# A change to a kernel

A Trainium2 kernel in raw Bass. Each change is traced through the code before it is run; then its result is given, and at the end why.

## The inputs

From the reference program:

~~~python
kernel_name = 'mk_xattn_ffn_d1_seqx_r2_62bb82'
~~~

The reference program's inputs, by name, type and shape:

~~~text
x: float32 [2, 2048, 512]
ctx_1024: float32 [2, 128, 512]
L0_xattn_Wq: float32 [512, 512]
L0_xattn_Wkv: float32 [512, 1024]
L0_ffn_w_gate: float32 [1536, 512]
L0_ffn_w_up: float32 [1536, 512]
L0_ffn_w_down: float32 [512, 1536]
~~~

## The kernel

This version passes the check below. Parts that the changes do not touch are left out, as marked.

~~~python
from contextlib import ExitStack
import concourse.bass as bass
from concourse import mybir
P = 128
B, S, D = 2, 2048, 512
KV = 128
I = 1536
T = B * S
EPS = 1e-5
QMAX = 32767.0
TINY = 1e-12
BLK = 32
# ... lines 13 to 15 left out
OC = I // P
UPG = OC // 2
# ... lines 18 to 20 left out
NBLK = OC * D // BLK
# ... lines 22 to 27 left out
W_BANK = (0, 1, 2, 3, 4, 5, 6, 2, 3, 4, 5, 6)
W_ORDER = (2, 3, 0, 1, 7, 8, 4, 5, 6, 9, 10, 11)
W_EARLY = 2
W_LAST = 9
# ... lines 32 to 34 left out
def low_count(c):
    return W_ORDER.index(c) + 1
# ... lines 37 to 73 left out
    after, part_of, part_after, ring = {}, {t: 28 + t for t in range(4)}, {}, []
# ... lines 75 to 94 left out
def need(eng, sem, value):
    if isinstance(value, int) and value <= 0:
        return
    eng.wait_ge(sem, value)
def build(nc, x, ctx_in, wq_in, wkv_in, wg_in, wu_in, wd_in, out):
# ... lines 100 to 108 left out
    with ExitStack() as stack:
        def sem(name):
            return stack.enter_context(nc.semaphore(name))
        big = stack.enter_context(nc.sbuf_tensor("big", [P, 51200], F32))
# ... lines 113 to 129 left out
        wd_prep = part(HT0 + 2048, 6144).bitcast(F16).rearrange("p (l c n) -> p l c n", l=2, c=OC)
# ... lines 131 to 139 left out
        WD = part(U0, 6144).bitcast(F16).rearrange("p (l c n) -> p l c n", l=2, c=OC)
# ... lines 141 to 238 left out
        wt_mm, wt_hi, wt_lo, wd_st = sem("wt_mm"), sem("wt_hi"), sem("wt_lo"), sem("wd_st")
# ... lines 240 to 242 left out
        col_max, col_all = sem("col_max"), sem("col_all")
        xinv_d, hq_d, hhi_d, hlo_d = sem("xinv_d"), sem("hq_d"), sem("hhi_d"), sem("hlo_d")
        g_mm, g_ev, g_mx = sem("g_mm"), sem("g_ev"), sem("g_mx")
        g_st = [sem("g_st0"), sem("g_st1")]
        u_mm, u_ev, u_mx = sem("u_mm"), sem("u_ev"), sem("u_mx")
        u_st = [sem("u_st0"), sem("u_st1")]
        sign_ev = sem("sign_ev")
        sign_st = [sem("sign_st0"), sem("sign_st1")]
        g_ld = [sem(f"g_ld{j}") for j in range(N_LD)]
        ginv_d, qact_d, qdve_d, abs_d, sig_d, r_d, a_mx = (sem(n) for n in ("ginv_d", "qact_d", "qdve_d", "abs_d",
                                                                         "sig_d", "r_d", "a_mx"))
        p_st = [sem(f"p_st{k}") for k in range(4)]
        p_ld = [sem(f"p_ld{k}") for k in range(4)]
        sinv_d, bact_d, bdve_d = sem("sinv_d"), sem("bact_d"), sem("bdve_d")
        uinv_d, ra_d, o_mx = sem("uinv_d"), sem("ra_d"), sem("o_mx")
        c_ld = [sem(f"c_ld{x}") for x in range(8)]
        sign_ld = [sem(f"sign_ld{s}") for s in range(3)]
        us_d, hold_st, held_last = sem("us_d"), sem("hold_st"), sem("held_last")
        sgn_ld = [sem(f"sgn_ld{s}") for s in range(4)]
        sgn_d, pr_d, ph_d = sem("sgn_d"), sem("pr_d"), sem("ph_d")
        d1_mm, d1_ev, d1_use = sem("d1_mm"), sem("d1_ev"), sem("d1_use")
        d1_st = sem("d1_st")
        d1_ld = [sem("d1_ld0"), sem("d1_ld1")]
        last_ld = sem("last_ld")
        it_ld = [sem(f"it_ld{s}") for s in range(RING)]
        uq_d, oq_d, ohi_d, olo_d = sem("uq_d"), sem("oq_d"), sem("ohi_d"), sem("olo_d")
        so_d, rho_d = sem("so_d"), sem("rho_d")
        dn_mm, sn_mm, first_mm, fin_d = sem("dn_mm"), sem("sn_mm"), sem("first_mm"), sem("fin_d")
        x2_ld = [sem("x2_ld0"), sem("x2_ld1")]
        out_st = [sem("out_st0"), sem("out_st1")]
        block = stack.enter_context(nc.Block())
        def batch(g):
            return g // GPB
        def steps(n):
            return range((3 * n + 1) // 2, (3 * n + 4) // 2)
        def signs_given(n):
            m = n - B_UNIT - 2
            return 0 if m < 0 else min(2 * m if m <= 6 else 12 + 3 * (m - 6), NS)
        def held(n):
            return (p_st + [hold_st, held_last])[n - STAY]
        def held_stored(eng, n):
            eng.wait_ge(held(n), 16 if n >= STAY + 4 else 16 * (PARKED // 4) + 16)
        def h_turned(eng, g):
            eng.wait_ge((wd_turned, wu_turned)[g % 2], 16 * TI * ((g + 1) // 2))
        def slot_free(eng, c):
            eng.wait_ge(o_mx, c + 1)
            if c % 2 == 0:
                eng.wait_ge(ph_d, c // 2 + 1)
        def d1_stored(eng, m):
            eng.wait_ge(d1_st, 16 * m + 16)
        @block.sync
        def _(sp):
            sp.dma_start(ctx_sb, ctx_in.rearrange("b s d -> s b d")).then_inc(ctx_ld, 16)
            sp.dma_start(wq, wq_in.rearrange("(k p) n -> p k n", p=P)).then_inc(wq_ld, 16)
            sp.dma_start(wkv[:, :, 0:D], wkv_in.rearrange("(k p) n -> p k n", p=P)[:, :, 0:D]).then_inc(wk_ld, 16)
            sp.dma_start(wkv[:, :, D:2 * D], wkv_in.rearrange("(k p) n -> p k n", p=P)[:, :, D:2 * D]).then_inc(wv_ld, 16)
            for g in range(NG):
                sp.dma_start(X[:, g].rearrange("p i d -> p (i d)"), x_v[g // GPB, g % GPB]).then_inc(x_ld[g], 16)
                if 1 <= g < 3:
                    g = g - 1
                    c = slice(g * OC // 2, (g + 1) * OC // 2)
                    sp.dma_start(WN.rearrange("p (c d) -> p c d", c=OC)[:, c],
                                 wg_in.rearrange("(c p) d -> p c d", p=P)[:, c]).then_inc(wg_ld[g], 16)
            with nc.sync.Fori(0, NG) as g:
                sp.wait_ge(x2_d_s, TI * g + TI)
                sp.dma_start(x2_d[g], X[:, g].rearrange("p i d -> p (i d)")).then_inc(x2_st, 16)
            def turn_up_weights(l, k):
                sp.dma_start(WU[:, l, k].rearrange("p (c o) -> p c o", c=OC), W_NAT[:, l, k * I:(k + 1) * I],
                             transpose=True).then_inc(wu_turned, 16)
            def turn_down_weights(l, h):
                sp.dma_start(wd_prep[:, l, :, h * P:(h + 1) * P], W_NAT[:, l, h * I:(h + 1) * I],
                             transpose=True).then_inc(wd_turned, 16)
            def turn_half(u):
                g = u // 2 + 1
                turned = hx[:, g % 2].rearrange("p (k i t) -> p k i t", k=KC, i=TI)
                if u % 2 == 0:
                    sp.wait_ge(hq_d, KC + g)
                    need(sp, hlo_d, KC + g - 2 if g > 2 else 0)
                for i in range(u % 2 * 2, u % 2 * 2 + 2):
                    sp.dma_start(turned[:, :, i], hq[:, g % 2, i * D:(i + 1) * D],
# ... lines 323 to 329 stand in the diff
                    if g == 4 and n >= 2:
                        turn_up_weights(0, n - 2)
                        turn_up_weights(1, n - 2)
                    if g == 6 and 2 <= n:
                        sp.wait_ge(wt_lo, 2 * OC + 3 * n - 3)
                        turn_down_weights(0, n - 2)
                        turn_down_weights(1, n - 2)
                    sp.wait_ge(g_ev, g * UPG + n + 1)
                    sp.dma_start(gate_d[g * UPG + n], gate_out[:, n % 2]).then_inc(g_st[n % 2], 16)
                    sp.wait_ge(sign_ev, g * UPG + n + 1)
                    sp.dma_start(sign_d[g * UPG + n], (sign_early if g < 3 else sign_late)[:, n % 2]).then_inc(sign_st[n % 2], 16)
                    if g * UPG + n < 2 * (NG - 1):
                        turn_half(g * UPG + n)
            for g in range(4):
                park_gate(g)
            sp.wait_ge(wt_lo, 2 * OC)
            sp.dma_start(WN.rearrange("p (h n) -> p h n", h=KC),
                         wd_in.rearrange("(h p) n -> p h n", p=P)).then_inc(wn_ld[2], 16)
            for g in range(4, NG - 1):
                park_gate(g)
            sp.wait_ge(wd_turned, 16 * (2 * KC + H_EVEN))
            sp.dma_start(wd_d, wd_prep.rearrange("p l c n -> p (l c n)")).then_inc(wd_st, 16)
            def fetch_gate(i):
                need(sp, g_ld[(i - 6) % N_LD], 16 * ((i - 6) // N_LD))
                sp.dma_start(place(i), gate_d[tile_of(i)]).then_inc(g_ld[(i - 6) % N_LD], 16)
            def park_sign(n):
                sp.wait_ge(sign_ev, n + 1)
                sp.dma_start(sign_d[n], sign_late[:, n % 2]).then_inc(sign_st[n % 2], 16)
            for s in range(2):
                sp.wait_ge(g_st[s], 16 * STAY // 2)
            for i in range(6, 9):
                fetch_gate(i)
            for n in range(STAY, STAY + 3):
                park_sign(n)
            sp.wait_ge(wd_st, 16)
            for i in range(9, 12):
                fetch_gate(i)
            park_sign(STAY + 3)
            for i in range(12, 15):
                fetch_gate(i)
            for n in range(STAY + 4, NU):
                park_sign(n)
            sp.wait_ge(g_mx, STAY)
            fetch_gate(15)
            sp.wait_ge(g_mm, NU)
            for i in range(17, KEPT):
                fetch_gate(i)
            for s in range(2):
                sp.wait_ge(sign_st[s], 16 * NU // 2)
            fetch_gate(16)
            def refill(i):
                x = BENCH[i - KEPT]
                later = [j for j in range(i + 1, NU) if j >= KEPT and BENCH[j - KEPT] == x]
                if later:
                    sp.wait_ge(p_st[(i - KEPT) % 4], 16 * ((i - KEPT) // 4) + 16)
                    fetch_gate(later[0])
            def first_gates(n):
                for i in range(KEPT, NU):
                    x = BENCH[i - KEPT]
                    if x not in BENCH[:i - KEPT] and n == (30 if x == 8 else UPG * (x // 2 + 1) + 1):
                        sp.wait_ge(u_mm, UPG * (x // 2 + 1))
                        fetch_gate(i)
            def park_product(i):
                sp.wait_ge(a_mx, i + 1)
                k = i - KEPT
                need(sp, p_st[k % 4], 16 * (k // 4))
                sp.dma_start(prod_d[k], place(i)).then_inc(p_st[k % 4], 16)
            def park_up(n):
                sp.wait_ge(u_ev, n + 1)
                sp.dma_start(up_d[n], up_place(n)).then_inc(held(n) if n >= STAY else u_st[n % 2], 16)
            def fetch_product(k):
                x = BACK[k]
                if k == 0 or 10 <= k < 12:
                    sp.wait_ge(u_mm, UPG * (x // 2 + 1))
                else:
                    q = TURN.index(KEPT + BACK.index(x)) if x in BACK[:k] else TURN.index(KEPT + max(
                        j for j in range(len(BENCH)) if BENCH[j] == x))
                    sp.wait_ge((bact_d, bdve_d)[q % 2], q // 2 + 1)
                sp.wait_ge(p_st[k % 4], 16 * (k // 4) + 16)
                need(sp, p_ld[k % 4], 16 * (k // 4))
# ... lines 410 to 454 left out
            wd_v = wd_d.rearrange("p (l c n) -> p l c n", l=2, c=OC)
# ... lines 456 to 608 left out
        def _(pe):
# ... lines 610 to 653 left out
                need(pe, xt_ev, n - 1)
                for k in range(KC):
                    mm = turn(ps[:, n % 2, k * P:(k + 1) * P], X[:, n // TI, n % TI, k * P:(k + 1) * P])
                mm.then_inc(xt_mm, 1)
            def scores(n):
                g, i = n // TI, n % TI
                if i == 0:
                    need(pe, exp_d, TI * (g - 1))
                pe.wait_ge(xt_ev, n + 1)
                for k in range(KC):
                    mm = nc.tensor.matmul(ps[:, 2 + g % 2, i * P:(i + 1) * P], xTs[:, n % 2, k], M[:, k, batch(g)],
                                          start=(k == 0), stop=(k == KC - 1))
                mm.then_inc(sc_mm, 1)
            def turn_p(g):
                need(pe, pt_ev, g)
                for i in range(TI):
                    pe.wait_ge(exp_d, TI * g + i + 1)
                    mm = turn(ps[:, 4, i * P:(i + 1) * P], Pe[:, i])
                mm.then_inc(pt_mm, 1)
            def attend(n):
                pe.wait_ge(pt_ev, n // TI + 1)
                need(pe, x2_d_s, n - 1)
                mm = nc.tensor.matmul(ps[:, 5 + n % 2], PTs[:, n // TI % 2, n % TI], V[:, batch(n // TI)],
                                      start=True, stop=True)
                mm.then_inc(av_mm, 1)
            def turn_h(n):
                need(pe, ht_ev, n)
                pe.wait_ge(h2_d, n + 1)
                for k in range(KC):
                    mm = turn(ps[:, 7, k * P:(k + 1) * P], H[:, 0, n, k * P:(k + 1) * P])
                mm.then_inc(ht_mm, 1)
            def turn_weights(c):
                bank = W_BANK[c]
                pe.wait_ge(w_deq, (2 * c + 4) // 3)
                if bank == 4 and c < 5:
                    pe.wait_ge(pt_ev, NG)
                if bank > 4 and c < 7:
                    pe.wait_ge(x2_d_s, NT + bank - 6)
                if bank in W_BANK[:c]:
                    pe.wait_ge(wt_lo, low_count(W_BANK.index(bank)))
                for k in range(KC):
                    mm = turn(ps[:, bank, k * P:(k + 1) * P], WN[:, c * D + k * P:c * D + (k + 1) * P])
                mm.then_inc(wt_mm, 1)
            turn_x(0)
            pe.wait_ge(pro_ev, 12)
            for n in range(W_SLOT + W_LAST):
                if n + 1 < NT:
                    turn_x(n + 1)
                if n % TI == 2 and TI <= n < NT + TI:
                    turn_p(n // TI - 1)
                if n < NT:
                    scores(n)
                if PV_LAG <= n < NT + PV_LAG:
                    attend(n - PV_LAG)
                if W_SLOT <= n < W_SLOT + W_LAST:
                    if n == W_SLOT:
                        pe.wait_ge(xt_ev, NT)
                        pe.wait_ge(exp_d, NT)
                    turn_weights(n - W_SLOT)
                if H_LAG <= n < TI + H_LAG:
                    turn_h(n - H_LAG)
            def keep_warm(count, square, width, bank):
                for _ in range(count):
                    nc.tensor.matmul(ps[0:width, bank, 0:width], square, square, start=True, stop=True)
            keep_warm(4, ident, P, 7)
            pe.wait_ge(col_max, 2)
            nc.tensor.transpose(ps[0:1, 7, 0:P], col["hmx"], ident).then_inc(ht_mm, 1)
            pe.wait_ge(ht_ev, TI + 1)
            nc.tensor.transpose(col["hall"], h_row, ident[0:1, 0:1]).then_inc(col_all, 1)
            def unit(w, g, n, done):
                for j in range(2):
                    o = (2 * n + j) * P
                    for k in range(KC):
                        if done is g_mm and isinstance(g, int) and g + n + j == 0:
                            pe.wait_ge(hlo_d, k + 1)
                        for a, b in ((0, 0), (1, 0), (0, 1)):
                            mm = nc.tensor.matmul(ps[:, 2 * (n % 2) + j], w[:, a, k, o:o + P], XT[:, g, b, k],
                                                  start=(k == 0 and a + b == 0), stop=(k == KC - 1 and b == 1))
                mm.then_inc(done, 1)
            def product(w, g, mm_sem, ev_sem):
# ... lines 734 to 743 stand in the diff
                product(WG, g, g_mm, g_ev)
            gate(0)
            with nc.tensor.Fori(1, NG) as g:
                gate(g)
            pe.wait_ge(wu_turned, 16 * (2 * KC + H_ODD))
            def raise_unit(g, n):
                b = 2 * ((n + 2) % 4)
                for j in range(2):
                    o = (2 * (n % UPG) + j) * P
                    for k in range(KC):
                        for a, c in ((0, 0), (1, 0), (0, 1)):
                            mm = nc.tensor.matmul(ps[:, b + j], WU[:, a, k, o:o + P], XT[:, g, c, k],
                                                  start=(k == 0 and a + c == 0), stop=(k == KC - 1 and c == 1))
                mm.then_inc(u_mm, 1)
            for n in range(2 * UPG):
                if 2 <= n < 4:
                    pe.wait_ge(g_ev, NU - 4 + n + 1)
                need(pe, u_ev, n - 3)
                raise_unit(n // UPG, n)
            with nc.tensor.Fori(1, NG // 2) as t:
                for n in range(2 * UPG):
                    pe.wait_ge(u_ev, 2 * UPG * t + n - 3)
                    raise_unit(2 * t + n // UPG, n)
            def first_pass(j):
                b0 = 4 * (j % 2)
                need(pe, d1_ev, 2 * j - 2)
                for n in range(UPG):
                    t = UPG * j + n
                    if j == 0:
                        pe.wait_ge(wd_ld[n], 16)
                    pe.wait_ge(ph_d, t + 1)
                    for i in range(TI):
                        for c in range(2):
                            for b in range(2):
                                mm = nc.tensor.matmul(ps[:, b0 + i], halves[:, PART[t], c * 512 + i * P:c * 512 + i * P + P],
                                                      WD[:, b, 2 * n + c], start=(n == 0 and c + b == 0),
                                                      stop=(n == UPG - 1 and c + b == 2))
                        if n == UPG - 1 and i % 2:
                            mm.then_inc(d1_mm, 1)
            def down_whole(j):
                need(pe, fin_d, 4 * j - 2)
                if j == 0:
                    pe.wait_ge(d1_ev, 6)
                for n in range(UPG):
                    q = UPG * j + n
                    pe.wait_ge(ohi_d, q + 1)
                    pe.wait_ge(olo_d, q + 1)
                    for i in range(TI):
                        for c in range(2):
                            at = slice(c * 512 + i * P, c * 512 + i * P + P)
                            for a, b in ((0, 0), (0, 1), (1, 0)):
                                o = Qf[:, HALF[whole(q)], at] if a else hi_place(q)[:, at]
                                mm = nc.tensor.matmul(ps[:, i], o, WD[:, b, 2 * n + c], start=(n == 0 and c + a + b == 0),
                                                      stop=(n == UPG - 1 and c + a == 2))
                        if n == UPG - 1 and i % 2:
                            mm.then_inc(dn_mm, 1)
                    if q == 0:
                        mm.then_inc(first_mm, 1)
            def down_split(j):
                need(pe, fin_d, 4 * j)
                if j == 0:
                    pe.wait_ge(d1_ev, 2 * len(SPLIT))
                if j + 1 == len(SPLIT):
                    pe.wait_ge(rho_d, NS)
                    for i in range(TI):
                        for n in range(UPG):
                            for c in range(2):
                                at = slice(c * 512 + i * P, c * 512 + i * P + P)
                                mm = nc.tensor.matmul(ps[:, 4 + i], halves[:, PART[UPG * j + n], at], WD[:, 0, 2 * n + c],
                                                      start=(n == 0 and c == 0), stop=(n == UPG - 1 and c == 1))
                        mm.then_inc(sn_mm, 1)
                    return
                for n in range(UPG):
                    t = UPG * j + n
                    pe.wait_ge(rho_d, t + 1)
                    for i in range(TI):
                        for c in range(2):
                            at = slice(c * 512 + i * P, c * 512 + i * P + P)
                            mm = nc.tensor.matmul(ps[:, 4 + i], halves[:, PART[t], at], WD[:, 0, 2 * n + c],
                                                  start=(n == 0 and c == 0), stop=(n == UPG - 1 and c == 1))
# ... lines 824 to 834 left out
        def _(act):
# ... lines 836 to 878 left out
                                     bias=negm[:, n:n + 1]).then_inc(late_d, 1)
            def scale_late(n):
                act.wait_ge(rs2_d, NG)
                act.wait_ge(late_d, TI)
                act.wait_ge(hcol_d, NT // 2 + 2)
                nc.scalar.activation(H[:, NG - 1, n % TI], H[:, NG - 1, n % TI], ACT.Copy,
                                     scale=rs2[:, n:n + 1]).then_inc(late_d, 1)
            def take_hT(n):
                act.wait_ge(ht_mm, n + 1)
                t = n * P
                copy(first_h[:, :, t:t + P], ps[:, 7].rearrange("p (k t) -> p k t", k=KC)).then_inc(ht_ev, 1)
            def weights_hi(c, bank):
                act.wait_ge(wt_mm, c + 1)
                copy(WG[:, 0, :, c * P:(c + 1) * P], ps[:, bank].rearrange("p (k o) -> p k o", k=KC)).then_inc(wt_hi, 1)
            def natural_hi(m, c):
                if c == 0:
                    act.wait_ge(w_deq, 8 + 8 * m)
                    if m == 2:
                        act.wait_ge(wu_turned, 16 * (2 * KC + H_ODD))
                    else:
                        act.wait_ge(hq_d, KC + NG - 1)
                copy(natural(0, m, c), WN[:, c * D:(c + 1) * D].rearrange("p (k o) -> p k o", k=KC)).then_inc(wt_hi, 1)
            take_xT(0)
            for n in range(W_SLOT + W_LAST + 1):
                if n + 1 < NT:
                    take_xT(n + 1)
                if H_LAG < n <= TI + H_LAG:
                    take_hT(n - H_LAG - 1)
                if n % TI == 1 and TI <= n < NT + TI:
                    for i in (2, 3):
                        exps(n - 1 - TI + i)
                if X2_LAG < n <= NT + X2_LAG:
                    spread(n - X2_LAG - 1)
                    for i in LATE_AT.get(n, ()):
                        centre(NT - TI + i)
                if W_SLOT < n <= W_SLOT + W_LAST:
                    weights_hi(n - W_SLOT - 1, W_BANK[n - W_SLOT - 1])
                if n % TI == 0 and TI <= n < NT + TI:
                    for i in (0, 1):
                        exps(n - TI + i)
                if n % TI == 2 and TI <= n < NT + TI:
                    take_pT(n // TI - 1)
            act.wait_ge(xinv_d, 1)
            for k in range(KC):
                nc.scalar.activation(hq[:, 0, k * 512:(k + 1) * 512], first_h[:, k], ACT.Copy,
                                     scale=col["xinv"]).then_inc(hq_d, 1)
            def h_int(g):
                if g == 2:
                    act.wait_ge(hlo_d, KC)
                if g > 2:
                    h_turned(act, g - 2)
                if g + 1 == NG:
                    act.wait_ge(late_d, 2 * TI)
                nc.scalar.activation(hq[:, g % 2], H[:, g].rearrange("p i d -> p (i d)"), ACT.Copy,
                                     scale=col["xinv"]).then_inc(hq_d, 1)
            h_int(1)
            for n in range(NT - TI, NT):
                scale_late(n)
            def take_gate(g, turned=None):
                for n in range(UPG):
                    kept = isinstance(g, int) and g * UPG + n >= STAY
                    dst = shelf[:, SHELF[n]] if kept else gate_out[:, n % 2]
                    act.wait_ge(g_mm, g * UPG + n + 1)
                    if not kept:
                        need(act, g_mx, g * UPG + n - 1)
                    elif n == 0:
                        act.wait_ge(wd_turned, 16 * (2 * KC + H_EVEN))
                    if not kept and not (isinstance(g, int) and g == 0 and n < 2):
                        act.wait_ge(g_st[n % 2], 16 * (g * (UPG // 2) + n // 2))
                    copy(dst, ps[:, 2 * (n % 2):2 * (n % 2) + 2].rearrange("p b w -> p (b w)")).then_inc(g_ev, 1)
                    u = g * UPG + n if isinstance(g, int) else NU
                    if u % 2 and u < 2 * NG - 3:
                        h_int((u + 3) // 2)
                    if turned is not None:
                        for c in (range(2 * n, 2 * n + 2) if turned == 1 else range(3 * n, min(3 * n + 3, OC))):
                            natural_hi(turned, c)
                    act.wait_ge(g_ev, g * UPG + n + 1)
                    if not (isinstance(g, int) and g == 0 and n < 2):
                        act.wait_ge(sign_st[n % 2], 16 * (g * (UPG // 2) + n // 2))
                    early = u < 3 * UPG
# ... lines 959 to 966 stand in the diff
            take_gate(3, 1)
            with nc.scalar.Fori(4, 6) as g:
                take_gate(g)
            take_gate(6, 2)
            take_gate(7)
            def take_up(n):
                b = 2 * ((n + 2) % 4)
                act.wait_ge(u_mm, n + 1)
                if n < STAY:
                    need(act, u_mx, n - 1)
                    need(act, u_st[n % 2], 8 * (n - n % 2))
                else:
                    q = TURN.index(KEPT + BACK.index(HOLD[n - STAY]))
                    act.wait_ge((bact_d, bdve_d)[q % 2], q // 2 + 1)
                copy(up_place(n), ps[:, b:b + 2].rearrange("p b w -> p (b w)")).then_inc(u_ev, 1)
            def gate_ready(i):
                if i >= 6:
                    act.wait_ge(g_ld[(i - 6) % N_LD], 16 * ((i - 6) // N_LD) + 16)
            def gate_int(i):
                gate_ready(i)
                need(act, sig_d, i - 1)
                nc.scalar.activation(g_int[:, i % 2], place(i), ACT.Copy, scale=col["ginv"]).then_inc(qact_d, 1)
            def gate_abs(i):
                gate_ready(i)
                need(act, a_mx, i - 1)
                nc.scalar.activation(g_abs[:, i % 2], place(i), ACT.Abs, scale=col["ginv"]).then_inc(abs_d, 1)
            def sigmoid(i):
                if i % 3 == 0:
                    act.wait_ge(qact_d, i // 3 + 1)
                else:
                    act.wait_ge(qdve_d, 2 * (i // 3) + i % 3)
                act.wait_ge(abs_d, i + 1)
                nc.scalar.activation(place(i), g_int[:, i % 2], ACT.Sigmoid, scale=col["gsc"]).then_inc(sig_d, 1)
            def settle(q):
                i = TURN[q]
                if KEPT <= i < KEPT + PARKED:
                    act.wait_ge(p_ld[(i - KEPT) % 4], 16 * ((i - KEPT) // 4) + 16)
                if q >= 2:
                    d = TURN.index((q - 2) // 2)
                    act.wait_ge((bact_d, bdve_d)[d % 2], d // 2 + 1)
                nc.scalar.activation(Q[:, half_of(q)], turned_from(i), ACT.Copy, scale=col["sinv"]).then_inc(bact_d, 1)
            act.wait_ge(ginv_d, 1)
            for n in range(NU):
                if n < A_UNITS:
                    for i in steps(n):
                        if i % 3 == 0:
                            gate_int(i)
                        gate_abs(i)
                        sigmoid(i)
                if n == B_UNIT:
                    act.wait_ge(sinv_d, 1)
                if B_UNIT <= n < B_UNIT + 8:
                    for q in range(6 * (n - B_UNIT), 6 * (n - B_UNIT) + 6, 2):
                        settle(q)
                take_up(n)
            act.wait_ge(uinv_d, 1)
            for s in range(2):
                act.wait_ge(u_st[s], 16 * STAY // 2)
            def up_int(c):
                if c in LOADS:
                    l = LOADS.index(c)
                    act.wait_ge(c_ld[l % 8], 16 * (l // 8) + 16)
                need(act, o_mx, c - 3)
                nc.scalar.activation(r_int[:, c % 4], seat(c), ACT.Abs if c % 2 else ACT.Copy,
                                     scale=col["uinv"]).then_inc(ra_d, 1)
            def product_hi(t):
                act.wait_ge(pr_d, t + 1)
                if t in PART_AFTER:
                    slot_free(act, PART_AFTER[t])
                nc.scalar.activation(halves[:, PART[t]], seat(2 * t), ACT.Copy, scale=D1_SCALE).then_inc(ph_d, 1)
            def take_d1(m):
                act.wait_ge(d1_mm, m + 1)
                if m:
                    d1_stored(act, m - 1)
                b = 4 * (m // 2 % 2) + 2 * (m % 2)
                copy(d1_stage(m), ps[:, b:b + 2].rearrange("p b w -> p (b w)")).then_inc(d1_ev, 1)
                act.wait_ge(d1_ev, m + 1)
                nc.scalar.dma_start(d1_d[m // 2, m % 2], d1_stage(m)).then_inc(d1_st, 16)
            up_int(0)
            for t in range(NS):
# ... lines 1047 to 1079 left out
        def _(dve):
# ... lines 1081 to 1168 left out
            def weights_lo(c):
                dve.wait_ge(wt_hi, c + 1)
                hi, lo = (WG[:, l, :, c * P:(c + 1) * P] for l in range(2))
                nc.vector.tensor_tensor(lo, ps[:, W_BANK[c]].rearrange("p (k o) -> p k o", k=KC), hi,
                                        ALU.subtract).then_inc(wt_lo, 1)
            def natural_lo(m, c):
                dve.wait_ge(wt_hi, m * OC + c + 1)
                if m == 2 and c == 0:
                    dve.wait_ge(wu_turned, 16 * (2 * KC + H_ODD))
                nc.vector.tensor_tensor(natural(1, m, c), WN[:, c * D:(c + 1) * D].rearrange("p (k o) -> p k o", k=KC),
                                        natural(0, m, c), ALU.subtract).then_inc(wt_lo, 1)
            dve.wait_ge(pro_ev, 6)
            linked(nc.vector.tensor_reduce(wmean, wqT, AX.X, ALU.add))
            scalar2(wmean, wmean, -1.0 / D, 1.0)
            for m in range(KC):
                last = nc.vector.tensor_scalar(wqT[:, m], wqT[:, m], wmean[:, m:m + 1], None, ALU.add)
            last.then_inc(pro_c, 1)
            for g in range(2):
                for i in range(TI):
                    stats1(TI * g + i)
                var1(g)
                linked(block_max(g, 2, wg_ld[g]))
            for n in range(NT + H_LAG + 2):
                if n % TI == 0 and TI <= n < NT + TI:
                    score_max(n // TI - 1)
                if X2_LAG <= n < NT + X2_LAG:
                    residual(n - X2_LAG)
                if n + 2 * TI < NT:
                    stats1(n + 2 * TI)
                    if n % TI == TI - 1:
                        var1(n // TI + 2)
                if X2_LAG <= n < NT + X2_LAG:
                    mean2(n - X2_LAG)
                if n % TI == 1 and X2_LAG + TI < n <= NT + X2_LAG + 1:
                    var2((n - 1 - X2_LAG) // TI - 1)
                if n == 0:
                    block_scales(0)
                if n == 1:
                    common_scale(0, 0)
                if W_SLOT + 4 <= n < W_SLOT + 4 + W_EARLY:
                    weights_lo(W_ORDER[n - W_SLOT - 4])
                for i in LATE_AT.get(n - 1, ()):
                    h_max(NT - TI + i)
                if H_LAG + 1 < n <= NT - 3 * TI + H_LAG + 1:
                    h_max(n - H_LAG - 2)
                if n in PAIR_AT:
                    h_max(PAIR_AT[n])
            def quant_scale(scale, inv, tmp, rec, whole, factor):
                scalar2(col[tmp], col[whole], factor, 1.0 / QMAX)
                scalar2(col[scale], col[tmp], TINY, None, ALU.max, ALU.bypass)
                linked(nc.vector.reciprocal(col[rec], col[scale]))
                return nc.vector.tensor_scalar(col[inv], col[rec], factor, None, ALU.mult)
            dve.wait_ge(hcol_d, NT // 2 + 2)
            dve.wait_ge(rs2_d, NG)
            linked(nc.vector.tensor_tensor(hcol[:, NT // 2 - 2:], hcol[:, NT // 2 - 2:], rs2[:, NT - TI:], ALU.mult))
            nc.vector.tensor_reduce(col["hmx"], hcol, AX.X, ALU.max).then_inc(col_max, 1)
            dve.wait_ge(ht_mm, TI + 1)
            linked(nc.vector.tensor_reduce(col["fin"][0:1], ps[0:1, 7, 0:P], AX.X, ALU.max))
            nc.vector.tensor_copy(h_row, col["fin"][0:1].to_broadcast([1, P])).then_inc(ht_ev, 1)
            for c in W_ORDER[W_EARLY:W_EARLY + 2]:
                weights_lo(c)
            dve.wait_ge(col_all, 2)
            quant_scale("xs", "xinv", "gt", "grc", "hall", 1.0).then_inc(xinv_d, 1)
            dve.wait_ge(x2_st, 16 * NG)
            for k in range(KC):
                src, hi, lo = hq[:, 0, k * 512:(k + 1) * 512], XT[:, 0, 0, k], XT[:, 0, 1, k]
                dve.wait_ge(hq_d, k + 1)
                nc.vector.tensor_copy(hi, src).then_inc(hhi_d, 1)
                dve.wait_ge(hhi_d, k + 1)
                nc.vector.tensor_tensor(lo, src, hi, ALU.subtract).then_inc(hlo_d, 1)
            for c in W_ORDER[W_EARLY + 2:W_LAST]:
                weights_lo(c)
            def split_h(g):
                hi, lo = (XT[:, g, l].rearrange("p k t -> p (k t)") for l in range(2))
                h_turned(dve, g)
                nc.vector.tensor_copy(hi, hx[:, g % 2]).then_inc(hhi_d, 1)
                dve.wait_ge(hhi_d, g + KC)
                nc.vector.tensor_tensor(lo, hx[:, g % 2], hi, ALU.subtract).then_inc(hlo_d, 1)
            scalar2(col["fg"], col["xs"], col["pw0"], 1.0)
            def gate_max(g, turned=None, units=range(UPG)):
                for n in units:
                    dve.wait_ge(g_ev, g * UPG + n + 1)
                    kept = isinstance(g, int) and g * UPG + n >= STAY
# ... lines 1252 to 1259 stand in the diff
                        for c in (range(2 * n, 2 * n + 2) if turned == 1 else range(3 * n, min(3 * n + 3, OC))):
                            natural_lo(turned, c)
            gate_max(0)
            gate_max(1, units=range(2))
            linked(block_max(0, 1, wn_ld[1]))
            block_scales(1)
            common_scale(1, 2)
            gate_max(1, units=range(2, UPG))
            gate_max(2)
            gate_max(3, 1)
            gate_max(4, units=range(2))
            linked(block_max(0, 1, wn_ld[2]))
            block_scales(2)
            common_scale(2, 3)
            gate_max(4, units=range(2, UPG))
            gate_max(5)
            gate_max(6, 2)
            gate_max(7)
            dve.wait_ge(g_mx, NU)
            nc.vector.tensor_reduce(col["gmx"], gcol, AX.X, ALU.max).then_inc(col_max, 1)
            dve.wait_ge(col_all, 5)
            quant_scale("gsc", "ginv", "gt", "grc", "gall", col["fg"]).then_inc(ginv_d, 1)
            scalar2(col["fu"], col["xs"], col["pw1"], 1.0)
            def up_max(n):
                dve.wait_ge(u_ev, n + 1)
                nc.vector.tensor_reduce(ucol[:, n:n + 1], up_place(n), AX.X, ALU.max,
                                        apply_absolute_value=True).then_inc(u_mx, 1)
            def gate_int(i):
                if i >= 6:
                    dve.wait_ge(g_ld[(i - 6) % N_LD], 16 * ((i - 6) // N_LD) + 16)
                need(dve, sig_d, i - 1)
                nc.vector.tensor_scalar(g_int[:, i % 2], place(i), col["ginv"], None, ALU.mult).then_inc(qdve_d, 1)
            def sig_int(i):
                dve.wait_ge(sig_d, i + 1)
                need(dve, a_mx, i - 1)
                nc.vector.tensor_scalar(s_int[:, i % 2], place(i), 65536.0, 65535.0, ALU.mult, ALU.min).then_inc(r_d, 1)
            def gate_product(i):
                dve.wait_ge(abs_d, i + 1)
                dve.wait_ge(r_d, i + 1)
                s = i % 2
                nc.vector.tensor_tensor_reduce(place(i), g_abs[:, s], s_int[:, s], 1.0, scol[:, s:s + 1],
                                               ALU.mult, ALU.max, scol[:, s:s + 1]).then_inc(a_mx, 1)
            def settle(q):
                i = TURN[q]
                if KEPT <= i < KEPT + PARKED:
                    dve.wait_ge(p_ld[(i - KEPT) % 4], 16 * ((i - KEPT) // 4) + 16)
                if q >= 2:
                    d = TURN.index((q - 2) // 2)
                    dve.wait_ge((bact_d, bdve_d)[d % 2], d // 2 + 1)
                nc.vector.tensor_scalar(Q[:, half_of(q)], turned_from(i), col["sinv"], None, ALU.mult).then_inc(bdve_d, 1)
            def give_sign(t):
                h = HALF[split(t)]
                q = TURN.index((split(t) + 6) % NU)
                dve.wait_ge((bact_d, bdve_d)[q % 2], q // 2 + 1)
                dve.wait_ge(sgn_ld[t % 4], 16 * (t // 4) + 16)
                nc.vector.tensor_tensor(Q[:, h], Q[:, h], sgn_in[:, t % 4], ALU.mult).then_inc(sgn_d, 1)
            dve.wait_ge(ginv_d, 1)
            for n in range(NU):
                if n < A_UNITS:
                    for i in steps(n):
                        if (i + 1) % 3 and i + 1 < NU:
                            gate_int(i + 1)
                        sig_int(i)
                        gate_product(i)
                if n == B_UNIT:
                    dve.wait_ge(a_mx, NU)
                    nc.vector.tensor_reduce(col["smx"], scol, AX.X, ALU.max).then_inc(col_max, 1)
                    scalar2(col["su"], col["gsc"], 1.0 / 65536.0, 1.0)
                    dve.wait_ge(col_all, 6)
                    quant_scale("ssc", "sinv", "st", "src", "sall", col["su"]).then_inc(sinv_d, 1)
                    dve.wait_ge(sinv_d, 1)
                if B_UNIT <= n < B_UNIT + 8:
                    for q in range(6 * (n - B_UNIT) + 1, 6 * (n - B_UNIT) + 6, 2):
                        settle(q)
                if n + 4 >= NU:
                    up_max(n)
                if n >= B_UNIT:
                    for t in range(signs_given(n), min(signs_given(n + 1), LATE_SIGNS)):
                        give_sign(t)
                if n + 4 < NU:
# ... lines 1340 to 1461 left out
~~~

## The check

Each version is built for the chip and then run in the instruction-level simulator with its race detector on. The run must end, and the outputs must be finite and agree with the reference within bounds. A version can fail by a data race, a semaphore race, a deadlock, NaN or inf, wrong values, a read of memory that it has not written, or a refusal by the build. The simulator fills memory that was never written with NaN and refuses most reads of bytes that still belong to an earlier tile.

## Change 1, to the kernel above

~~~diff
--- before.py
+++ after.py
@@ -323,7 +323,7 @@
                                  transpose=True).then_inc((wd_turned, wu_turned)[g % 2], 16)
             def park_gate(g):
                 for n in range(UPG):
-                    if g == 0 and n == 3:
+                    if g == 0 and n == 4:
                         sp.wait_ge(wt_lo, OC)
                         sp.dma_start(WN.rearrange("p (c d) -> p c d", c=OC),
                                      wu_in.rearrange("(c p) d -> p c d", p=P)).then_inc(wn_ld[1], 16)
@@ -734,10 +734,10 @@
                 for n in range(UPG):
                     need(pe, ev_sem, g * UPG + n - 1)
                     if isinstance(g, int) and g == 0 and ev_sem is g_ev:
-                        pe.wait_ge(wt_lo, (low_count(1), low_count(8), low_count(8), low_count(8), low_count(9), OC)[n])
+                        pe.wait_ge(wt_lo, (low_count(1), low_count(8), low_count(5), low_count(6), low_count(9), OC)[n])
                     unit(w, g, n, mm_sem)
-                    if isinstance(g, int) and g == 0 and ev_sem is g_ev and n < OC - W_LAST:
-                        turn_weights(W_LAST + n)
+                    if isinstance(g, int) and g == 0 and ev_sem is g_ev and 1 <= n <= OC - W_LAST:
+                        turn_weights(W_LAST + n - 1)
             def gate(g):
                 if not (isinstance(g, int) and g == 0):
                     pe.wait_ge(hlo_d, g + KC)
@@ -959,8 +959,8 @@
                     if u < 2 or u == 3 * UPG:
                         act.wait_ge(hq_d, KC + 1 if early else KC + NG - 1)
                     nc.scalar.activation((sign_early if early else sign_late)[:, n % 2], dst, ACT.Sign).then_inc(sign_ev, 1)
-                    if u < OC - W_LAST:
-                        weights_hi(W_LAST + u, W_BANK[W_LAST + u])
+                    if 1 <= u <= OC - W_LAST:
+                        weights_hi(W_LAST + u - 1, W_BANK[W_LAST + u - 1])
             take_gate(0)
             for g in range(1, 3):
                 take_gate(g)
@@ -1252,8 +1252,8 @@
                     nc.vector.tensor_reduce(gcol[:, bass.ds(g * UPG + n, 1)], shelf[:, SHELF[n]] if kept else gate_out[:, n % 2],
                                             AX.X, ALU.max, apply_absolute_value=True).then_inc(g_mx, 1)
                     u = g * UPG + n if isinstance(g, int) else NU
-                    if u < OC - W_LAST:
-                        weights_lo(W_LAST + u)
+                    if 1 <= u <= OC - W_LAST:
+                        weights_lo(W_LAST + u - 1)
                     if u % 2 and 3 <= u < 2 * NG:
                         split_h(u // 2)
                     if turned is not None:
~~~

### Trace

1. The diff, hunk by hunk.
 - SP `park_gate`: the reload of `WN` from `wu_in` (`wn_ld[1]`, guarded by `wt_lo >= OC`) moves from g=0, n=3 to g=0, n=4.
 - PE `product`: the `wt_lo` thresholds for g=0 change at n=2 and n=3. `turn_weights(9..11)` (PSUM banks 4, 5, 6, `wt_mm`) move from after units 0, 1, 2 to after units 1, 2, 3.
 - ACT `take_gate`: `weights_hi(9..11)` (`WG` high part, `wt_hi`) move from u=0, 1, 2 to u=1, 2, 3.
 - DVE `gate_max`: `weights_lo(9..11)` (`WG` low part, `wt_lo`) move the same way, and at u=3 the call now stands in front of `split_h(1)`.

2. Counts. `W_ORDER = (2, 3, 0, 1, 7, 8, 4, 5, 6, 9, 10, 11)` gives `low_count` 1, 2, 3, 4 for chunks 2, 3, 0, 1; 5, 6 for chunks 7, 8; 7, 8, 9 for chunks 4, 5, 6; and 10, 11, 12 for 9, 10, 11. The old tuple is (4, 6, 6, 6, 10, 12). The new one is (4, 6, 8, 9, 10, 12).

3. Does each unit of g=0 still find its weights? `o = (2 * n + j) * P` makes unit n read chunks 2n and 2n+1.
 - Unit 0: chunks 0, 1, count 4, waits 4.
 - Unit 1: chunks 2, 3, count 2, waits 6.
 - Unit 2: chunks 4, 5, count 8. In the old order `turn_weights(10)`, bank 5, waited for `low_count(5)` = 8 ahead of unit 2. That call now follows unit 2, and only `turn_weights(9)` with count 7 precedes it. The tuple's new entry `low_count(5)` = 8 supplies the missing wait.
 - Unit 3: chunks 6, 7, count 9. Old cover came from `turn_weights(11)`, which waited 9. The new entry `low_count(6)` = 9 supplies it.
 - Unit 4: chunks 8, 9, count 10, waits 10.
 - Unit 5: chunks 10, 11, count 12, waits `OC` = 12.
 Each low part waits for its high part through `dve.wait_ge(wt_hi, c + 1)`, so `wt_lo` covers both. All six close.

4. PSUM reuse. Unit n writes banks `2 * (n % 2) + j`: 0, 1 for even n, 2, 3 for odd n. Banks 0, 1 last held chunks 0, 1, whose lows are counted by 4. Banks 2, 3 last held chunks 7, 8, counted by 6, which unit 1 waits for. Units 2 to 5 wait `need(pe, ev_sem, g * UPG + n - 1)`: unit 2 for `g_ev >= 1` and unit 3 for `g_ev >= 2`, the evacuation of the same pair. `turn_weights(9)` writes bank 4 and waits 7 (chunk 4's low read), 10 writes bank 5 and waits 8, 11 writes bank 6 and waits 9. The ACT readers of those banks, `weights_hi(4..6)`, precede the lows. No unit of the gate phase uses banks 4 to 6. The Trainium skill's PSUM page asks for a guard by bank and quadrant, and every new pairing has one. `raise_unit(0)` starts at bank 4 much later, after PE has passed gate 0's unit 5, which waited for 12. No collision remains.

5. Is the count of each semaphore still tied to one increment? `wt_mm` goes 10, 11, 12 in PE order. `weights_hi(9)` waits 10 and raises `wt_hi` to 10, and so on. `weights_lo(9)` waits `wt_hi >= 10` and makes `wt_lo` 10. Before `gate_max(0)`, DVE runs `W_ORDER[W_EARLY:W_EARLY + 2]` and `W_ORDER[W_EARLY + 2:W_LAST]`, so `wt_lo` reaches 9 first. Each counter has its increments in the same sequence as before.

6. Are exactly three chunks done on each engine? `OC - W_LAST` = 3. PE: n=1, 2, 3 give chunks 9, 10, 11. ACT and DVE: `1 <= u <= 3` gives the same. For g=1, u starts at 6, outside the range; in a `Fori`, u = `NU`, outside as well. The ACT and DVE `W_BANK` indices stay at 9 to 11.

7. Can the engines block each other? Run by hand.
 - PE: unit 0, unit 1, turn 9 (wt_lo 7), unit 2 (g_ev 1, wt_lo 8), turn 10, unit 3 (g_ev 2, wt_lo 9), turn 11, unit 4 (g_ev 3, wt_lo 10), unit 5 (g_ev 4, wt_lo 12).
 - ACT u=0: evacuates, sign. u=1: `g_mm >= 2`, evacuates, `h_int(2)`, sign, `weights_hi(9)` on `wt_mm >= 10`, which PE gives right after unit 1 with no wait on ACT beyond chunk 8. u=2: needs `g_mx >= 1` and the first store of slot 0, then `weights_hi(10)`. u=3: `g_mx >= 2`, `h_int(3)`, sign, `weights_hi(11)` on 12, given after unit 3.
 - DVE u=1: `g_mx` 2, then low 9. u=2: low 10. u=3: `g_mx` 4, low 11, then `split_h(1)`.
 Unit 4's wait for 10 is met by DVE at u=1, and unit 5's wait for 12 by DVE at u=3. On PE, that needs only unit 3 and turn 11. No cycle.

8. SP within this ring. At n=3 SP no longer waits for `wt_lo` 12. Left at n=3 it would still have been reachable; at n=4 it waits for DVE's u=3. What does that step need from SP? ACT at u=3 needs `g_st[1]` and `sign_st[1]` at 16 (store n=1), and `h_int(3)` needs `h_turned(act, 1)`, from `turn_half(0)` and `turn_half(1)` at n=0 and n=1. `turn_half(2)` at n=2 needs `hq_d >= KC + 2`, raised by `h_int(2)` at u=1 before `weights_hi(9)`. All precede SP's n=4. ACT u=4 needs `g_st[0] >= 32`, SP's n=2 store. No cycle.

9. `WN` overwrite. The reload at n=4 still waits `wt_lo >= OC`; chunk 11's low implies `wt_hi` 12 and `wt_mm` 12, so the last transpose has read `WN`. Its later user, `block_max(0, 1, wn_ld[1])`, follows `gate_max(1, units=range(2))`. Those units need `g_ev >= 8`, and ACT u=6 needs `g_st[0]` 48 from SP's n=4 store, behind the reload in program order. The reader has its own wait on `wn_ld[1]`.

10. Does anything newly run before the last transposes over bytes they read? `gate_out[:, 1]`, `sign_early` and `hq[:, 0]` can now be written at u=1 before turn 9. All three stay in use after `WN` is reloaded, so an overlap with `WN` would already clobber them. `turn_half(3)` now goes out without `wt_lo` 12, but `turn_half(2)` fills the other columns of the same `hx[:, 0]` without it too, and its `hq` wait is `hq_d`. `split_h(1)` still follows low 11. The gpsimd stream is left out, so any wait it has on `wt_lo` cannot be checked; the final totals it might see are unchanged.

11. Weighing. The riskiest new access is unit 2 reading `WG` chunk 5 ahead of `turn_weights(10)`; the new `low_count(5)` entry at n=2 closes it, as `low_count(6)` does for chunk 6 in unit 3. The second risk, SP waiting for `wt_lo` 12, closes at step 8. No fault appears in the printed lines, so the forecast is that the version passes.

Verdict before the run: it passes the check (chance of passing: 94 in 100).

### Result

The version passed the check.

## Why change 1 passed

A near version failed with a data race:

~~~text
RaceCondition: Single-core race (core 0)
READ(big) without proper synchronization with prior op WRITE(big) which is DVE instruction #241, but this READ is only synchronized with DVE instructions through #240.
Prior Instruction I-6627 : DVE TensorTensor wait:S[wt_hi]>=6 out=[dt.float16@big_set+72320:[[102400, 128], [1536, 4], [1, 128]]] in=[dt.float32@ps_set+2560:[[4096, 128], [1, 512]], dt.float16@big_set+66176:[[102400, 128], [1536, 4], [1, 128]]] op=AluOpType.subtract  update:S[wt_lo]++1
[cut]
~~~

From that version to this one:

~~~diff
--- before.py
+++ after.py
@@ -735,5 +735,5 @@
                     need(pe, ev_sem, g * UPG + n - 1)
                     if isinstance(g, int) and g == 0 and ev_sem is g_ev:
-                        pe.wait_ge(wt_lo, (low_count(1), low_count(8), low_count(8), low_count(8), low_count(9), OC)[n])
+                        pe.wait_ge(wt_lo, (low_count(1), low_count(8), low_count(5), low_count(6), low_count(9), OC)[n])
                     unit(w, g, n, mm_sem)
                     if isinstance(g, int) and g == 0 and ev_sem is g_ev and 1 <= n <= OC - W_LAST:
~~~

The easiest place to break was gate unit 2. It reads chunks 4 and 5 of `WG`, and before the change `turn_weights(10)`, issued ahead of it, made PE wait for `low_count(5)` = 8 to free bank 5. After the move only `turn_weights(9)` comes first, and it waits for `low_count(4)` = 7. The tuple's third entry, now `low_count(5)`, restores the 8. The fourth, `low_count(6)` = 9, does the same for chunk 6 in unit 3.

The near version differs only in that tuple and keeps `low_count(8)` = 6 in both places. Its message names a DVE subtract with `wait:S[wt_hi]>=6`, which is `weights_lo(5)`. The PSUM offset 2560 in rows of 4096 is bank 5, and the output is the low half of `WG`. The read is ordered only through DVE #240, which fits count 7 (chunk 4), while #241 is count 8. The reader is not named; it is likely the matmul of unit 2 that takes `w[:, 1, k, o:o + P]` for chunk 5. Unit 3 with chunk 6 would lack its wait in the same way; not run separately.

The deciding rule comes from the code and the message: PE must wait for the count of the last low part that it reads.

On a chip. No chip run of this version is shown, and a pass in the simulator leaves that open.

The trace in hindsight. The forecast was right. Step 3 decided it: it found that moving `turn_weights(10)` and `turn_weights(11)` removes the waits for 8 and 9, and that the new entries supply them. The near version's message confirms the first of these. Step 10 rests on left-out layout lines: its remark on an overlap with `WN` is an inference from later use, and the gpsimd stream is not printed. The passing run settles both doubts for the simulator, along with the absence of a deadlock argued in steps 7 and 8.

To carry over. When a PE call that contains a semaphore wait is moved past a matmul unit, list every operand chunk that the unit had covered only through that wait, and check that the unit's own threshold, counted in the producer's order (`W_ORDER` here), reaches each of them.
